# A change to a kernel

A Trainium2 kernel in raw Bass. Each change is traced through the code before it is run; then its result is given, and at the end why.

## The inputs

From the reference program:

~~~python
kernel_name = 'mk_vit_tower_cls_d1_tok_img1024_r4_2dd9b1'
~~~

The reference program's inputs, by name, type and shape:

~~~text
x: float32 [16, 3, 256, 256]
cls_tok: float32 [1, 1, 256]
L0_tok_scharr: float32 [2, 1, 3, 3]
L0_attn_W_qkv: float32 [256, 768]
L0_attn_W_out: float32 [256, 256]
L0_ffn_ln1_w: float32 [256]
L0_ffn_ln2_w: float32 [256]
L0_ffn_wqkv: float32 [384, 256]
L0_ffn_wo: float32 [256, 256]
L0_ffn_gate_w: float32 [8, 256]
L0_ffn_w13: float32 [8, 1024, 256]
L0_ffn_w2: float32 [8, 256, 512]
~~~

## The kernel

This version passes the check below. Parts that the changes do not touch are left out, as marked.

~~~python
from contextlib import ExitStack
import numpy as np
import concourse.bass as bass
from concourse import mybir
P = 128
ALU = mybir.AluOpType
ACT = mybir.ActivationFunctionType
AX = mybir.AxisListType
F32 = mybir.dt.float32
F32R = mybir.dt.float32r
BF16 = mybir.dt.bfloat16
I32 = mybir.dt.int32
U32 = mybir.dt.uint32
B, C3, HW = 16, 3, 256
D = 256
NT = HW // P
KT = D // P
NH, HD = 16, 16
NKV = 4
NE, FFN = 8, 512
FT = FFN // P
GRAY = (0.2989, 0.587, 0.114)
EPS = 1e-5
PAIRS = NH // 2
QC = P + 2
SC = QC + 2 * P + 2
KC = 2 * P + 2
TC = 3 * P
TOKENS = B * HW + 1
REGION = -(-(TOKENS + 2 * P) // P) * P
SLOTS = 2 * TOKENS
MT = -(-(SLOTS + NE * (P - 1)) // P)
MT += MT % 2
EPAIRS = (MT - 4) // 2
DUMP = NE * REGION
ITERS = B // 2
KV_HEADS = (NH, NKV)
K_TILES = (2, 1)
FIRST_OWN, BODY_OWN = 9, 54
RT = B * NT + 1
def constants():
# ... lines 42 to 49 left out
    def grow(ok):
        return np.where(ok, np.float32(0), neg)
# ... lines 52 to 63 left out
    ang = (pos[:, :, None] * inv[None, None, :]).astype(np.float32)
    rope = np.stack([np.cos(ang), np.sin(ang)], 1).astype(np.float32)
    prefix = np.concatenate([(k < m), np.ones((P, P))], 1).astype(np.float32)
    small = np.zeros((P, 256), np.float32)
# ... lines 68 to 75 left out
    return {"c_shift": shifts, "c_ident": ident, "c_masks": mask_s, "c_maskt": mask_t,
            "c_rope": rope, "c_prefix": prefix, "c_small": small}
def vit_tower(nc, x, cls_tok, scharr, wqkv1, wout1, ln1, ln2, wqkv2, wo2, gate, w13, w2,
              c_shift, c_ident, c_masks, c_maskt, c_rope, c_prefix, c_small, out):
    hs = nc.dram_tensor("hs", [DUMP + 2 * P, D], F32, kind="Internal").ap()
    ys = nc.dram_tensor("ys", [MT * P, D], F32, kind="Internal").ap()
    rs = nc.dram_tensor("rs", [B, P, NT * D], F32, kind="Internal").ap()
    qd = [nc.dram_tensor(f"qd{s}", [2, 2, P, 2 * P], F32, kind="Internal").ap() for s in range(2)]
    kd = [nc.dram_tensor(f"kd{s}", [2, 2, P, 2 * P], F32, kind="Internal").ap() for s in range(2)]
    sems = {}
    root = ExitStack()
    def sem(name):
        if name not in sems:
            sems[name] = root.enter_context(nc.semaphore(name))
        return sems[name]
    def sb(ctx, name, shape, dt=F32):
        return ctx.enter_context(nc.sbuf_tensor(name, shape, dt))
    with root:
# ... lines 94 to 100 left out
        unit = [root.enter_context(nc.psum_tensor(f"unit{n}", [P, 2, 512], F32)) for n in range(2)]
        bank = [unit[n // 2][:, n % 2] for n in range(4)]
        bank += [root.enter_context(nc.psum_tensor(f"bank{n}", [P, 512], F32))[:] for n in range(4, 8)]
        A = ExitStack()
# ... lines 105 to 108 left out
        mask_t = sb(A, "mask_t", [P, 2, TC], BF16)
        rope = sb(A, "rope", [P, 2, NT, 8])
        taps = sb(A, "taps", [P, 2, 3, 3])
        band = sb(A, "band", [P, 2, 3, P])
# ... lines 113 to 125 left out
        for s in range(2):
# ... lines 127 to 129 left out
            z.xin = sb(A, f"xin{s}", [P, NT, C3, HW])
            z.gray = sb(A, f"gray{s}", [P, NT, HW + 2])
            z.halo = sb(A, f"halo{s}", [6, NT, HW])
            z.h0 = sb(A, f"h0{s}", [P, NT, D])
            z.tmp = sb(A, f"tmp{s}", [P, NT, D])
            z.y = sb(A, f"y{s}", [P, NT, D])
            z.hn = sb(A, f"hn{s}", [P, NT, D])
            z.yT = sb(A, f"yT{s}", [P, KT, 2 * P])
            z.xn = z.hn
            z.res = sb(A, f"res{s}", [P, NT, D])
            z.qhl = sb(A, f"qhl{s}", [P, 2, 2, 2 * P], F32R)
            z.khl = sb(A, f"khl{s}", [P, 2, 2, 2 * P], F32R)
            z.v = [sb(A, f"v1{s}", [P, NT, NH, HD + 1]), sb(A, f"v2{s}", [P, NT, NKV, HD + 1])]
            z.qkv = sb(A, f"qkv{s}", [P, NT, 24, HD])
            z.rot = sb(A, f"rot{s}", [P, NT, 20, HD])
# ... lines 145 to 160 left out
            z.top = sb(A, f"top{s}", [P, NT, 8])
            z.idx = sb(A, f"idx{s}", [P, NT, 8], U32)
            z.oh = sb(A, f"oh{s}", [P, NT, 2, NE])
            z.pick = sb(A, f"pick{s}", [P, NT, NE], BF16)
            z.rk = sb(A, f"rk{s}", [P, NT, NE])
            z.rsel = sb(A, f"rsel{s}", [P, NT, 2, NE])
            z.ro = sb(A, f"ro{s}", [P, NT, 6])
            z.ew = sb(A, f"ew{s}", [P, NT, 2])
            z.posf = sb(A, f"posf{s}", [P, NT, 2])
            z.pos = sb(A, f"pos{s}", [P, NT, 2], I32)
            z.qst = sb(A, f"qst{s}", [P, NH, 2 * P], F32R)
            z.kst = [sb(A, f"kst0{s}", [P, NH, KC], F32R), sb(A, f"kst1{s}", [P, NKV, KC], F32R)]
        A.close()
        M = ExitStack()
        w13s = sb(M, "w13s", [P, KT, NE, 2 * FFN])
        w2s = sb(M, "w2s", [P, FT, NE, D])
        lnm = sb(M, "lnm", [P, KT])
        nt = sb(M, "nt", [P, NE])
        gt = sb(M, "gt", [P, NE, 33])
        start = sb(M, "start", [P, NE])
        over = sb(M, "over", [P, NE, MT])
        tile_e = sb(M, "tile_e", [P, MT])
        tile_s = sb(M, "tile_s", [P, MT])
        tile_l = sb(M, "tile_l", [P, MT])
        cap = sb(M, "cap", [P, MT])
        tile_i = sb(M, "tile_i", [P, 2, MT], I32)
        zrow = sb(M, "zrow", [P, D])
        zposf = sb(M, "zposf", [P, 2, NE])
        zpos = sb(M, "zpos", [P, 2, NE], I32)
        eqs = sb(M, "eqs", [P, RT * 2, NE])
        yposf = sb(M, "yposf", [P, RT, 2])
        ypos = sb(M, "ypos", [P, RT, 2], I32)
        xt = [sb(M, f"xt{n}", [P, D]) for n in range(2)]
        xT = [sb(M, f"xT{n}", [P, KT, P]) for n in range(2)]
        sg = [sb(M, f"sg{n}", [P, FFN]) for n in range(2)]
        gu = [sb(M, f"gu{n}", [P, FFN]) for n in range(2)]
        guT = [sb(M, f"guT{n}", [P, FT, P]) for n in range(2)]
        yo = [sb(M, f"yo{n}", [P, D]) for n in range(2)]
        fr = [sb(M, f"fr{n}", [P, NT, D]) for n in range(2)]
        fy = [sb(M, f"fy{n}", [P, NT, 2, D]) for n in range(2)]
        fw = [sb(M, f"fw{n}", [P, NT, 2]) for n in range(2)]
        fidx = [sb(M, f"fidx{n}", [P, NT, 2], I32) for n in range(2)]
        fo = [sb(M, f"fo{n}", [P, NT, D]) for n in range(2)]
        M.close()
        block = root.enter_context(nc.Block())
        FRONT = ["load", "gray", "conv", "sum1", "norm1", "tr_y1", "v1", "qk1"]
        ATTEND = [[f"s{n}{a}" for n in range(PAIRS)] + [f"mt{a}"] + [f"st{n}{a}" for n in range(PAIRS)] + [f"pv{a}"]
                  for a in range(2)]
        BETWEEN_MIDDLE = {0: ["o1"], 1: ["tr_o1"], 2: ["out1"], 3: ["norm2"], 4: ["hn"], 5: ["tr_y2"], 7: ["qkv2"],
                          8: ["rope"], 9: ["qk2"]}
        BETWEEN_BACK = {0: ["o2"], 1: ["tr_o2"], 2: ["out2"], 3: ["xn"], 4: ["tr_x"], 5: ["lgt"], 6: ["rank"],
                        7: ["scatter"]}
        BETWEEN_FRONT = {0: ["load"], 2: ["gray"], 3: ["conv"], 4: ["sum1"], 5: ["norm1"], 6: ["tr_y1"], 7: ["v1"],
                         8: ["qk1"]}
        assert sorted(sum(BETWEEN_FRONT.values(), [])) == sorted(FRONT)
        def run(ahead, s, a, others):
            mixed = []
            for n, stage in enumerate(ATTEND[a]):
                mixed.append((ahead, s, stage))
                for turns, steps in others:
                    mixed += [(turns, 1 - s, x) for x in steps.get(n, [])]
            return mixed
        BODY = (run(0, 1, 0, [(0, BETWEEN_MIDDLE)]) + run(0, 0, 1, [(0, BETWEEN_MIDDLE)])
                + run(0, 1, 1, [(0, BETWEEN_BACK), (1, BETWEEN_FRONT)])
                + run(1, 0, 0, [(0, BETWEEN_BACK), (1, BETWEEN_FRONT)]))
        FIRST = [(1, 0, x) for x in FRONT] + run(1, 0, 0, [(1, BETWEEN_FRONT)])
        LAST = [x for x in BODY if x[0] == 0]
        USES = {"conv": ["conv0", "conv1"], "tr_y1": ["tr_y1"], "qk1": ["q1", "k1"], "v1": ["v1"],
                "mt0": ["mt1"], "tr_o1": ["tr_o1"], "out1": ["out1"], "tr_y2": ["tr_y2"],
                "qkv2": ["qkv2a", "qkv2b"], "qk2": ["tr_q2", "tr_k2"], "mt1": ["mt2"], "tr_o2": ["tr_o2"],
                "out2": ["out2"], "tr_x": ["tr_x"], "lgt": ["lgt"], "rank": ["rank"]}
        class Part:
            def __init__(self, order, uses_before, own_before, turns):
                self.order = order
                self.uses = [(s, g) for _, s, stage in order for g in USES.get(stage, [])]
                self.uses_before, self.own_before = uses_before, own_before
                self.turns, self.place, self.i = turns, {}, 0
        first = Part(FIRST, 0, 0, 1)
        body = Part(BODY, len(first.uses), FIRST_OWN, ITERS - 1)
        last = Part(LAST, body.uses_before + body.turns * len(body.uses),
                    body.own_before + body.turns * BODY_OWN, 1)
        assert len(body.uses) % 2 == 0
        at = [first]
        def go_through(eng, stages):
            def steps(part, i):
                at[0] = part
                for ahead, s, stage in part.order:
                    if stage in stages:
                        stages[stage](i + ahead if ahead else i, s)
            steps(first, -1)
            with eng.Fori(0, ITERS - 1) as i:
                body.i = i
                steps(body, i)
            steps(last, ITERS - 1)
        def turn(n):
            return n * body.i if at[0] is body else 0
        def use_before(s, g):
            return at[0].uses_before + at[0].uses.index((s, g))
        def gbank(s, g):
            return bank[6 + use_before(s, g) % 2]
        def order_of(i, s, a):
            return i * 4 + 2 * a + s
        def wait_apart(eng, which, value, col):
            eng.wait_ge(which, value)
            if eng is pool_engine[0]:
                return eng.tensor_tensor(idle[:, col:col + 1], small[:, 0:1], small[:, 0:1], ALU.add)
            else:
                return eng.memset(idle[:, col:col + 1], 0.0)
        pool_engine = []
        def tile(t):
            return slice(t, t + 1) if isinstance(t, int) else bass.ds(t, 1)
        def wait_met(eng, which, value):
            if not (isinstance(value, int) and value <= 0):
                eng.wait_ge(which, value)
        def written(i, s, g):
            return sem("g_written"), turn(len(body.uses)) + use_before(s, g) + 1
        def read_sem(s, g):
            return sem(f"bank{6 + use_before(s, g) % 2}_read")
        def read(i, s, g):
            return read_sem(s, g), turn(len(body.uses) // 2) + use_before(s, g) // 2 + 1
        def g_free(pe, i, s, g):
            wait_met(pe, read_sem(s, g), turn(len(body.uses) // 2) + use_before(s, g) // 2)
        CLS = ["load", "shift_ok", "bn", "aggr", "var", "pow", "ln", "tr", "trc", "qkv", "kh", "kl", "vcopy",
               "kdma", "tro", "troc", "out", "res",
               "bn2", "aggr2", "var2", "pow2", "va2", "vb2", "pow2b", "y2", "hn2", "tr2", "tr2c", "qkv2", "qkv2c",
               "trk", "kh2", "kl2", "vcopy2", "kdma2", "tro2", "troc2", "out2", "x2", "res2",
               "bn3", "aggr3", "sq3", "var3", "pow3", "xn3", "tr3", "tr3c", "lgt", "lgtc",
               "max", "midx", "midf", "dif", "exp", "den", "w0", "w1", "oh0", "oh1", "cnt", "rank0", "pose", "posm",
               "posd", "posi", "scat"]
        def after(eng, name):
            eng.wait_ge(sem("cls"), CLS.index(name) + 1)
        def cstep(ins, name, check=[0]):
            ins.then_inc(sem("cls"), 1)
        Z = slots[0]
        @block.sync
        def _(sp):
            n_const = 0
            for dst, src in ((small[:], c_small), (ident[:], c_ident), (shift[:], c_shift), (rope[:], c_rope),
                             (w_qkv1[:], wqkv1), (w_out1[:], wout1), (w_qkv2[:], wqkv2), (w_out2[:], wo2),
                             (w_gate[:], gate), (lnw[:, 0], ln1), (lnw[:, 1], ln2),
# ... lines 301 to 315 left out
            for a in range(2):
# ... lines 317 to 321 left out
                for z in slots:
                    for part, row in ((0, 0), (1, 16), (0, 32), (1, 48)):
                        src = kd[a][part].rearrange("m (h d) q -> d (m h) q", d=HD)[:, 0:KV_HEADS[a], 0:2]
                        sp.dma_start(z.kst[a][row:row + 16, :, 0:2].bitcast(F32), src).then_inc(sem("kcls"), 16)
            def load(i, s):
                z = slots[s]
                wait_met(sp, sem("gray"), i * 2 + s - 1)
                for t in range(NT):
                    src = x[bass.ds(i * 2 + s, 1), :, t * P:(t + 1) * P, :].rearrange("o c p w -> p (o c) w")
                    sp.dma_start(z.xin[:, t], src).then_inc(sem(f"xin{s}"), 16)
            def halo(i, s):
                z = slots[s]
                sp.wait_ge(sem("gray"), i * 2 + s + 1)
                for dx in range(3):
                    sp.dma_start(z.halo[dx:dx + 1, 1], z.gray[P - 1:P, 0, dx:dx + HW]).then_inc(sem(f"halo{s}"), 16)
                    sp.dma_start(z.halo[3 + dx:4 + dx, 0], z.gray[0:1, 1, dx:dx + HW]).then_inc(sem(f"halo{s}"), 16)
            def stack(i, s, a):
                z = slots[s]
# ... lines 340 to 355 left out
            def maxrows(i, s, a):
                z = slots[s]
                sp.wait_ge(*read(i, s, f"mt{a + 1}"))
                for part in range(2):
                    sp.dma_start(z.qst[64 + part:65 + part].bitcast(F32), z.mT[part * NH:(part + 1) * NH])\
                        .then_inc(sem(f"mrow{a}{s}"), 16)
            def residual(i, s):
                z = slots[s]
                sp.wait_ge(sem("res"), i * 2 + s + 1)
                sp.dma_start(rs[bass.ds(i * 2 + s, 1)].rearrange("o p d -> p (o d)"),
                             z.res[:].rearrange("p t d -> p (t d)")).then_inc(sem(f"res_saved{s}"), 16)
            go_through(sp, {"load": load, "gray": halo, "qk1": lambda i, s: stack(i, s, 0),
                            "mt0": lambda i, s: maxrows(i, s, 0), "qk2": lambda i, s: stack(i, s, 1),
                            "mt1": lambda i, s: maxrows(i, s, 1), "xn": residual})
# ... lines 370 to 379 left out
            def tile_in(t, n):
                row = sp.value_load(tile_i[0:1, 1, t], min_val=0, max_val=DUMP - P)
                sp.dma_start(xt[n][:], hs[bass.ds(row, P), :]).then_inc(sem(f"xt{n}"), 16)
            def tile_out(t, n):
                sp.wait_ge(sem("yo"), t + 1)
                sp.dma_start(ys[bass.ds(t * P, P), :], yo[n][:]).then_inc(sem(f"ys{n}"), 16)
            def move(t, n, load=True):
                if load:
                    sp.wait_ge(sem("tr_e"), t + 2)
                    tile_in(tile(t + 3), 1 - n)
                tile_out(t - 1, 1 - n)
# ... lines 391 to 397 left out
            with sp.Fori(0, EPAIRS - 1) as j:
                move(j * 2 + 3, 1)
                move(j * 2 + 4, 0)
            move(MT - 3, 1, load=False)
            move(MT - 2, 0, load=False)
            move(MT - 1, 1, load=False)
            tile_out(MT - 1, 1)
            for n in range(2):
# ... lines 406 to 422 left out
        def _(pool):
            pool_engine.append(pool)
            pool.memset(edgew[:], 0.0).then_inc(sem("edgew_clear"), 1)
            for z in slots:
                pool.memset(z.gray[:], 0.0).then_inc(sem("cleared"), 1)
                pool.memset(z.halo[:], 0.0).then_inc(sem("cleared"), 1)
                pool.memset(z.v[0][:], 1.0).then_inc(sem("cleared"), 1)
# ... lines 430 to 442 left out
            def rsqrt(ins, outs, ready, done):
                pool.wait_ge(*ready)
                pool.tensor_tensor(outs, ins, small[:, 53:54].broadcast_to([P, ins.shape[1]]), ALU.pow).then_inc(*done)
# ... lines 446 to 451 left out
            for k in range(2):
                pool.indirect_dma_start(out=hs, out_offset=bass.IndirectOffsetOnAxis(ap=Z.pos[:, 0, k:k + 1], axis=0),
                                        in_=Z.xn[:, 0], in_offset=None).then_inc(sem(f"scat{k}"), 16)
            def rope_half(i, s):
                z = slots[s]
                pool.wait_ge(*read(i, s, "qkv2b"))
                x1, x2 = z.qkv[:, :, 0:20, 0:8], z.qkv[:, :, 0:20, 8:16]
                co = rope[:, 0].unsqueeze(2).broadcast_to([P, NT, 20, 8])
                si = rope[:, 1].unsqueeze(2).broadcast_to([P, NT, 20, 8])
                r2 = z.ra[:, 2].rearrange("p (t h d) -> p t h d", t=NT, h=20)
                r3 = z.ra[:, 3].rearrange("p (t h d) -> p t h d", t=NT, h=20)
# ... lines 463 to 467 left out
            def class_value(i, s, a):
                z = slots[s]
                pool.wait_ge(sem("pcls"), order_of(i, s, a) + 1)
                for t in range(NT):
                    pool.tensor_tensor(z.ocls[:, t], vc[a][:], z.pcls[:, t].unsqueeze(2).broadcast_to([P, NH, HD + 1]),
                                       ALU.mult).then_inc(sem("ocls"), 1)
            def scatter(i, s):
                z = slots[s]
                wait_apart(pool, sem("pos"), i * 2 + s + 1, 1)
                for t in range(NT):
                    for k in range(2):
                        pool.indirect_dma_start(
                            out=hs, out_offset=bass.IndirectOffsetOnAxis(ap=z.pos[:, t, k:k + 1], axis=0),
                            in_=z.xn[:, t], in_offset=None).then_inc(sem(f"scat{s}"), 16)
            go_through(pool, {
                "sum1": lambda i, s: rsqrt(slots[s].va[:], slots[s].rstd[:], (sem("va1"), i * 2 + s + 1), (sem("rstd1"), 1)),
                "out1": lambda i, s: rsqrt(slots[s].va[:], slots[s].rstd[:], (sem("va2"), i * 2 + s + 1), (sem("rstd2"), 1)),
                "norm2": lambda i, s: rsqrt(slots[s].vb[:], slots[s].rr[:], (sem("vb2"), i * 2 + s + 1), (sem("rr2"), 1)),
                "out2": lambda i, s: rsqrt(slots[s].va[:], slots[s].rr[:], (sem("va3"), i * 2 + s + 1), (sem("rr3"), 1)),
                "mt0": lambda i, s: class_value(i, s, 0), "mt1": lambda i, s: class_value(i, s, 1),
                "rope": rope_half, "scatter": scatter})
            pool.wait_ge(sem("zpos"), 1)
            for e in range(NE):
                for k in range(2):
                    pool.indirect_dma_start(out=hs, out_offset=bass.IndirectOffsetOnAxis(ap=zpos[:, k, e:e + 1], axis=0),
                                            in_=zrow[:], in_offset=None).then_inc(sem("zero"), 16)
            pool.wait_ge(sem("ys_all"), 16)
            def gather(s, t, k, done):
                pool.indirect_dma_start(out=fy[s][:, t, k], out_offset=None, in_=ys,
                                        in_offset=bass.IndirectOffsetOnAxis(ap=fidx[s][:, t, k:k + 1], axis=0))\
                    .then_inc(done, 16)
            with pool.Fori(0, ITERS) as i:
                for s in range(2):
                    pool.wait_ge(sem(f"idled{s}"), i + 1)
                    wait_apart(pool, sem(f"fidx{s}"), i + 1, 2 + s).then_inc(sem(f"idled{s}"), 1)
                    for t in range(NT):
                        for k in range(2):
                            gather(s, t, k, sem(f"fy{s}"))
            pool.wait_ge(sem("cls_fidx"), 1)
            for k in range(2):
                gather(0, 0, k, sem("cls_fy"))
        @block.scalar
        def _(act):
            act.wait_ge(sem("const"), 16 * 14)
            def ccopy(dst, src, name, before):
                after(act, before)
                act.activation(dst, src, ACT.Copy).then_inc(sem("cls"), 1)
            fb = bank[6]
            for (name, before) in (("trc", "tr"), ("troc", "tro"), ("tr2c", "tr2"), ("qkv2c", "qkv2"),
                                   ("troc2", "tro2"), ("tr3c", "tr3")):
                if name == "qkv2c":
                    ccopy(Z.qkv[:, 0], fb[:, 0:384], name, before)
                else:
                    ccopy(Z.yT[:, :, 0:P], fb[:, 0:2 * P], name, before)
            after(act, "dif")
            act.activation(Z.ew[:, 0, 0:1], Z.ew[:, 0, 0:1], ACT.Exp).then_inc(sem("cls"), 1)
            def edges(i, s):
                z = slots[s]
                act.wait_ge(*written(i, s, "conv0"))
                act.activation(z.h0[:], gbank(s, "conv0")[:], ACT.Abs, scale=0.5).then_inc(read_sem(s, "conv0"), 1)
                act.wait_ge(*written(i, s, "conv1"))
                act.activation(z.tmp[:], gbank(s, "conv1")[:], ACT.Abs, scale=0.5).then_inc(read_sem(s, "conv1"), 1)
            def take(i, s, g, dst, src, scale=1.0):
                act.wait_ge(*written(i, s, g))
                act.activation(dst, src, ACT.Copy, scale=scale).then_inc(read_sem(s, g), 1)
            def high(i, s, a, g, key, dst, src, scale):
                act.wait_ge(*written(i, s, g))
                act.activation(dst, src, ACT.Copy, scale=scale).then_inc(sem(f"{key}hi{a}"), 1)
            def class_weight(i, s, a):
                z = slots[s]
                take(i, s, f"mt{a + 1}", z.mT[:], gbank(s, f"mt{a + 1}")[0:32, 0:2 * P])
                act.wait_ge(sem("dcls"), order_of(i, s, a) + 1)
                act.activation(z.pcls[:], z.pcls[:], ACT.Exp).then_inc(sem("pcls"), 1)
            def exponentials(i, s, a, p):
                act.wait_ge(sem("st"), order_of(i, s, a) * PAIRS + p + 1)
                wait_met(act, sem("pv"), order_of(i, s, a) * PAIRS + p - 1)
                act.activation(prob[p % 2][:], unit[p % 2][:, :, 0:TC], ACT.Exp).then_inc(sem("exp"), 1)
            def full(s, g):
                return gbank(s, g)[:].rearrange("p (k q) -> p k q", k=2)
            def high1(i, s):
                high(i, s, 0, "q1", "q", slots[s].qhl[:, 0], full(s, "q1"), 0.25)
                high(i, s, 0, "k1", "k", slots[s].khl[:, 0], full(s, "k1"), 1.0)
            def values1(i, s):
                act.wait_ge(*written(i, s, "v1"))
                for t in range(NT):
                    ins = act.activation(slots[s].v[0][:, t, :, 0:HD],
                                         full(s, "v1")[:, t].rearrange("p (h d) -> p h d", h=NH), ACT.Copy)
                ins.then_inc(read_sem(s, "v1"), 1)
            def rows2(i, s):
                for t, g in enumerate(("qkv2a", "qkv2b")):
                    take(i, s, g, slots[s].qkv[:, t].rearrange("p h d -> p (h d)"), gbank(s, g)[:, 0:384])
            def high2(i, s):
                high(i, s, 1, "tr_q2", "q", slots[s].qhl[:, 0], full(s, "tr_q2"), 0.25)
                high(i, s, 1, "tr_k2", "k", slots[s].khl[0:64, 0, 0], gbank(s, "tr_k2")[0:64, 0:256], 1.0)
            def second_share(i, s):
                z = slots[s]
                act.wait_ge(sem("dtop"), i * 2 + s + 1)
                act.activation(z.ew[:, :, 0], z.ew[:, :, 0], ACT.Exp).then_inc(sem("etop"), 1)
            share = {"conv": edges, "qk1": high1, "v1": values1, "qkv2": rows2, "qk2": high2, "lgt": second_share}
            for g in ("tr_y1", "tr_o1", "tr_y2", "tr_o2", "tr_x"):
                share[g] = lambda i, s, g=g: take(i, s, g, slots[s].yT[:], full(s, g))
            for a in range(2):
                share[f"mt{a}"] = lambda i, s, a=a: class_weight(i, s, a)
                for n in range(PAIRS):
                    share[f"st{n}{a}"] = lambda i, s, a=a, n=n: exponentials(i, s, a, n)
            go_through(act, share)
            def expert_copy_in(t, n):
                act.wait_ge(sem("tr_e"), t + 1)
                act.activation(xT[n][:], bank[0][:, 0:2 * P], ACT.Copy).then_inc(sem("xT"), 1)
            def expert_hidden_T(t, n):
                act.wait_ge(sem("tr_g"), t + 1)
                act.activation(guT[n][:], bank[6][:], ACT.Copy).then_inc(sem("guT"), 1)
            def expert_silu(t, n):
                act.wait_ge(sem("up"), t + 1)
                act.activation(sg[n][:], bank[2 + 2 * n][:], ACT.Silu).then_inc(sem("silu"), 1)
            def expert_step(t, n, ahead=True):
                expert_hidden_T(t - 1, 1 - n)
                expert_silu(t, n)
                if ahead:
                    expert_copy_in(t + 1, 1 - n)
# ... lines 588 to 598 left out
        def _(pe):
            pe.wait_ge(sem("const"), 16 * 14)
            def transpose_blocks(dst, src, cols):
                return pe.transpose(dst, src, ident[:])
            def cmm(name, before, groups):
                after(pe, before)
                for dst, pairs in groups:
                    for n, (lt, rh) in enumerate(pairs):
                        ins = pe.matmul(dst, lt, rh, start=(n == 0), stop=(n == len(pairs) - 1))
                ins.then_inc(sem("cls"), 1)
            def ctr(name, before, src, cols=(P, P)):
                after(pe, before)
                for n, c in enumerate(cols):
                    ins = pe.transpose(fb[0:c, n * P:(n + 1) * P], src[:, n * P:n * P + c], ident[:])
                ins.then_inc(sem("cls"), 1)
# ... lines 614 to 621 left out
            cmm("out", "troc", [(fc[:, 0:D], [(fk[k], w_out1[:, k]) for k in range(KT)])])
            ctr("tr2", "hn2", Z.hn[:, 0])
            pe.wait_ge(sem("scaled_w"), 1)
            cmm("qkv2", "tr2c", [(fb[:, 0:384], [(fk[k], w_qkv2[:, k]) for k in range(KT)])])
            after(pe, "qkv2c")
            pe.transpose(fd[0:64, 0:P], Z.qkv[:, 0, 16:20, :].rearrange("p h d -> p (h d)"), ident[:])\
                .then_inc(sem("cls"), 1)
            ctr("tro2", "kdma2", Z.tmp[:, 0])
            cmm("out2", "troc2", [(fc[:, 0:D], [(fk[k], w_out2[:, k]) for k in range(KT)])])
            ctr("tr3", "xn3", Z.xn[:, 0])
            cmm("lgt", "tr3c", [(fc[:, 0:NE], [(fk[k], w_gate[:, k]) for k in range(KT)])])
            after(pe, "scat")
            pe.wait_ge(sem("masks"), 3)
# ... lines 635 to 637 left out
            pe.wait_ge(sem("cleared"), 20)
            def conv(i, s):
                z = slots[s]
                for f in range(2):
                    g_free(pe, i, s, f"conv{f}")
                    if f == 0:
                        pe.wait_ge(sem("gray"), i * 2 + s + 1)
                    for dx in range(3):
                        pe.matmul(gbank(s, f"conv{f}")[:], band[:, f, dx], z.gray[:, :, dx:dx + HW],
                                  start=(dx == 0), stop=False)
                    if f == 0:
                        pe.wait_ge(sem(f"halo{s}"), 16 * 6 * (i + 1))
                    pe.matmul(gbank(s, f"conv{f}")[:], edgew[:, f], z.halo[:], start=False, stop=True)\
                        .then_inc(sem("g_written"), 1)
            def tr(i, s, g, src, ready):
                g_free(pe, i, s, g)
                pe.wait_ge(sem(ready), i * 2 + s + 1)
                for k in range(KT):
                    for t in range(NT):
                        c = k * 2 * P + t * P
                        ins = pe.transpose(gbank(s, g)[:, c:c + P], src[:, t, k * P:(k + 1) * P], ident[:])
                ins.then_inc(sem("g_written"), 1)
            def project_T(i, s, g, w, c0):
                g_free(pe, i, s, g)
                for m in range(2):
                    for k in range(KT):
                        ins = pe.matmul(gbank(s, g)[:, m * 2 * P:(m + 1) * 2 * P],
                                        w[:, k, c0 + m * P:c0 + (m + 1) * P], slots[s].yT[:, k],
                                        start=(k == 0), stop=(k == KT - 1))
                ins.then_inc(sem("g_written"), 1)
            def project(i, s, g, w, c0):
                g_free(pe, i, s, g)
                for t in range(NT):
                    for k in range(KT):
                        ins = pe.matmul(gbank(s, g)[:, t * D:(t + 1) * D], slots[s].yT[:, k, t * P:(t + 1) * P],
                                        w[:, k, c0:c0 + D], start=(k == 0), stop=(k == KT - 1))
                ins.then_inc(sem("g_written"), 1)
# ... lines 675 to 694 left out
            def maxima_T(i, s, a):
                z = slots[s]
                g_free(pe, i, s, f"mt{a + 1}")
                pe.wait_ge(sem("nm"), order_of(i, s, a) + 1)
                for t in range(NT):
                    ins = pe.transpose(gbank(s, f"mt{a + 1}")[0:32, t * P:(t + 1) * P],
                                       z.nm[:, t].rearrange("p a h -> p (a h)").bitcast(F32), ident[:])
                ins.then_inc(sem("g_written"), 1)
            def values(i, s, a, p):
                z = slots[s]
                rep = (1, NH // NKV)[a]
                pe.wait_ge(sem("exp"), order_of(i, s, a) * PAIRS + p + 1)
                for u in range(2):
                    h = 2 * p + u
                    w = prob[p % 2][:, u]
                    c = slice(h * (HD + 1), (h + 1) * (HD + 1))
                    pe.matmul(bank[4][:, c], w[:, 0:P], z.v[a][:, 0, h // rep], start=True, stop=True)
                    pe.matmul(bank[5][:, c], w[:, P:2 * P], z.v[a][:, 0, h // rep], start=True, stop=False)
                    ins = pe.matmul(bank[5][:, c], w[:, 2 * P:TC], z.v[a][:, 1, h // rep], start=False, stop=True)
                ins.then_inc(sem("pv"), 1)
# ... lines 715 to 739 left out
            def project_qkv2(i, s):
                for t, g in enumerate(("qkv2a", "qkv2b")):
                    if t == 0:
                        pe.wait_ge(*read(i, s, "tr_y2"))
                    g_free(pe, i, s, g)
                    for k in range(KT):
                        ins = pe.matmul(gbank(s, g)[:, 0:384], slots[s].yT[:, k, t * P:(t + 1) * P], w_qkv2[:, k],
                                        start=(k == 0), stop=(k == KT - 1))
                    ins.then_inc(sem("g_written"), 1)
# ... lines 749 to 759 left out
                ins.then_inc(sem("g_written"), 1)
                for t in range(NT):
                    ins = pe.transpose(gbank(s, "tr_k2")[0:64, t * P:(t + 1) * P], rot[:, t, D:D + 64], ident[:])
                ins.then_inc(sem("g_written"), 1)
            def project_v1(i, s):
                pe.wait_ge(*read(i, s, "tr_y1"))
                project(i, s, "v1", w_qkv1, 2 * D)
            def project_qk1(i, s):
                project_T(i, s, "q1", w_qkv1, 0)
                project_T(i, s, "k1", w_qkv1, D)
            def project_out(i, s, a):
                pe.wait_ge(*read(i, s, f"tr_o{a + 1}"))
                project(i, s, f"out{a + 1}", (w_out1, w_out2)[a], 0)
            def logits(i, s):
                pe.wait_ge(*read(i, s, "tr_x"))
                g_free(pe, i, s, "lgt")
                for t in range(NT):
                    for k in range(KT):
                        ins = pe.matmul(gbank(s, "lgt")[:, t * NE:(t + 1) * NE],
                                        slots[s].yT[:, k, t * P:(t + 1) * P], w_gate[:, k],
                                        start=(k == 0), stop=(k == KT - 1))
                ins.then_inc(sem("g_written"), 1)
            def ranks(i, s):
                z = slots[s]
                g_free(pe, i, s, "rank")
                pe.wait_ge(sem("pick"), i * 2 + s + 1)
                gb = gbank(s, "rank")
                pe.matmul(gb[:, 0:NE], prefix[:, 0], z.pick[:, 0], start=True, stop=True)
                for c in (1, 2):
                    pe.matmul(gb[:, c * NE:(c + 1) * NE], prefix[:, c - 1], z.pick[:, 1], start=True, stop=False)
                    ins = pe.matmul(gb[:, c * NE:(c + 1) * NE], prefix[:, 1], z.pick[:, 0], start=False, stop=True)
                ins.then_inc(sem("g_written"), 1)
# ... lines 792 to 809 left out
            def expert_of(t):
                return pe.value_load(tile_i[0:1, 0, t], min_val=0, max_val=NE - 1)
            def turn_tokens(t, n, buffer_use):
                pe.wait_ge(sem(f"xt{n}"), 16 * buffer_use)
                for k in range(KT):
                    ins = pe.transpose(bank[0][:, k * P:(k + 1) * P], xt[n][:, k * P:(k + 1) * P], ident[:])
                ins.then_inc(sem("tr_e"), 1)
            def up(t, n):
                e = expert_of(tile(t))
                pe.wait_ge(sem("xT"), t + 1)
                for half in range(2):
                    for k in range(KT):
                        ins = pe.matmul(bank[2 + 2 * n + half][:], xT[n][:, k],
                                        w13s[:, k, bass.ds(e, 1), half * FFN:(half + 1) * FFN],
                                        start=(k == 0), stop=(k == KT - 1))
                ins.then_inc(sem("up"), 1)
            def turn_hidden(t, n):
                pe.wait_ge(sem("gu"), t + 1)
                for f in range(FT):
                    ins = pe.transpose(bank[6][:, f * P:(f + 1) * P], gu[n][:, f * P:(f + 1) * P], ident[:])
                ins.then_inc(sem("tr_g"), 1)
            def down(t, n):
                e = expert_of(tile(t))
                pe.wait_ge(sem("guT"), t + 1)
                for f in range(FT):
                    ins = pe.matmul(bank[(1, 7)[n]][:, 0:D], guT[n][:, f], w2s[:, f, bass.ds(e, 1), :],
                                    start=(f == 0), stop=(f == FT - 1))
                ins.then_inc(sem("down"), 1)
            def expert_step(t, n, buffer_use):
                turn_hidden(t - 1, 1 - n)
                up(t, n)
                if buffer_use is not None:
                    turn_tokens(t + 1, 1 - n, buffer_use)
                down(t - 1, 1 - n)
# ... lines 844 to 855 left out
        def _(dve):
            dve.wait_ge(sem("const"), 16 * 14)
            chain = [0]
            def link(ins):
                chain[0] += 1
                ins.then_inc(sem("dve_chain"), 1)
                dve.wait_ge(sem("dve_chain"), chain[0])
# ... lines 863 to 885 left out
            def d(name, f, *args, **kw):
                dve.wait_ge(c, CLS.index(name))
                f(*args, **kw).then_inc(c, 1)
            def cstats(x, n):
                d("bn" + n, dve.bn_stats, Z.bn[:, 0], x)
                d("aggr" + n, dve.bn_aggr, Z.st[:, 0], Z.bn[:, 0])
# ... lines 892 to 900 left out
            d("res", dve.tensor_tensor, Z.h0[:, 0], Z.h0[:, 0], bank[7][:, 0:D], ALU.add)
# ... lines 902 to 942 left out
            def made(s, name):
                at[0].place[s, name] = len(at[0].place) + 1
                return sem("vector_own"), 1
            def own(i, s, name):
                return sem("vector_own"), turn(BODY_OWN) + at[0].own_before + at[0].place[s, name]
            def gray(i, s):
                z = slots[s]
                dve.wait_ge(sem(f"xin{s}"), 32 * (i + 1))
                g = z.gray[:, :, 1:HW + 1]
                wait_met(dve, sem(f"halo{s}"), 96 * i)
                dve.tensor_scalar(g, z.xin[:, :, 0], GRAY[0], None, ALU.mult).then_inc(*made(s, "g1"))
                dve.wait_ge(*own(i, s, "g1"))
                dve.scalar_tensor_tensor(out=g, in0=z.xin[:, :, 1], scalar=GRAY[1], in1=g, op0=ALU.mult,
                                         op1=ALU.add).then_inc(*made(s, "g2"))
                dve.wait_ge(*own(i, s, "g2"))
                dve.scalar_tensor_tensor(out=g, in0=z.xin[:, :, 2], scalar=GRAY[2], in1=g, op0=ALU.mult,
                                         op1=ALU.add).then_inc(sem("gray"), 1)
            def stats(i, s, n, x, ready):
                z = slots[s]
                dve.wait_ge(*ready)
                for t in range(NT):
                    ins = dve.bn_stats(z.bn[:, t], x[:, t])
                ins.then_inc(*made(s, f"bn{n}"))
                wait_apart(dve, *own(i, s, f"bn{n}"), 0)
                for t in range(NT):
                    ins = dve.bn_aggr(z.st[:, t], z.bn[:, t])
                ins.then_inc(*made(s, f"st_{n}"))
                dve.wait_ge(*own(i, s, f"st_{n}"))
            def lowpart(i, s, a, g, key, dst, src, hi, scale):
                dve.wait_ge(sem(f"{key}hi{a}"), i * 2 + s + 1)
                dve.scalar_tensor_tensor(out=dst, in0=src, scalar=scale, in1=hi.bitcast(F32), op0=ALU.mult,
                                         op1=ALU.subtract).then_inc(read_sem(s, g), 1)
            def full(s, g):
                return gbank(s, g)[:].rearrange("p (k q) -> p k q", k=2)
# ... lines 977 to 993 left out
            def outputs(i, s, a):
# ... lines 995 to 1004 left out
                dve.tensor_tensor(z.tmp[:].rearrange("p t (h d) -> p t h d", h=NH), z.osum[:, :, :, 0:HD],
                                  z.rden[:].unsqueeze(3).broadcast_to([P, NT, NH, HD]), ALU.mult)\
                    .then_inc(sem(f"on{a}"), 1)
            def sum1(i, s):
                z = slots[s]
                dve.wait_ge(*read(i, s, "conv0"))
                dve.wait_ge(*read(i, s, "conv1"))
                dve.tensor_tensor(z.h0[:], z.h0[:], z.tmp[:], ALU.add).then_inc(sem("h0"), 1)
                stats(i, s, 1, z.h0, (sem("h0"), i * 2 + s + 1))
                dve.tensor_scalar(z.va[:], z.st[:, :, 1], EPS, None, ALU.add).then_inc(sem("va1"), 1)
            def norm1(i, s):
                z = slots[s]
                dve.wait_ge(sem("rstd1"), i * 2 + s + 1)
                for t in range(NT):
                    ins = dve.tensor_scalar(z.y[:, t], z.h0[:, t], z.st[:, t, 0:1], z.rstd[:, t:t + 1],
                                            ALU.subtract, ALU.mult)
                ins.then_inc(sem("ln1"), 1)
            def low1(i, s):
                z = slots[s]
                lowpart(i, s, 0, "q1", "q", z.qhl[:, 1], full(s, "q1"), z.qhl[:, 0], 0.25)
                lowpart(i, s, 0, "k1", "k", z.khl[:, 1], full(s, "k1"), z.khl[:, 0], 1.0)
            def sum2(i, s):
                z = slots[s]
                dve.wait_ge(*written(i, s, "out1"))
                dve.tensor_tensor(z.h0[:], z.h0[:], full(s, "out1"), ALU.add).then_inc(read_sem(s, "out1"), 1)
                stats(i, s, 2, z.h0, read(i, s, "out1"))
                dve.tensor_scalar(z.va[:], z.st[:, :, 1], EPS, None, ALU.add).then_inc(sem("va2"), 1)
            def norm2(i, s):
                z = slots[s]
                dve.wait_ge(sem("rstd2"), i * 2 + s + 1)
                dve.tensor_tensor(z.vb[:], z.rstd[:], z.rstd[:], ALU.mult).then_inc(*made(s, "vr"))
                for t in range(NT):
                    ins = dve.tensor_scalar(z.y[:, t], z.h0[:, t], z.st[:, t, 0:1], z.rstd[:, t:t + 1],
                                            ALU.subtract, ALU.mult)
                ins.then_inc(*made(s, "y2"))
                dve.wait_ge(*own(i, s, "vr"))
                dve.tensor_tensor(z.vb[:], z.vb[:], z.st[:, :, 1], ALU.mult).then_inc(*made(s, "vs"))
                dve.wait_ge(*own(i, s, "vs"))
                dve.tensor_scalar(z.vb[:], z.vb[:], EPS, None, ALU.add).then_inc(sem("vb2"), 1)
            def norm3(i, s):
                z = slots[s]
                dve.wait_ge(*own(i, s, "y2"))
                dve.wait_ge(sem("rr2"), i * 2 + s + 1)
                dve.wait_ge(sem(f"scat{s}"), 64 * i + 16)
                for t in range(NT):
                    ins = dve.tensor_scalar(z.hn[:, t], z.y[:, t], z.rr[:, t:t + 1], None, ALU.mult)
                ins.then_inc(sem("hn"), 1)
            def rope_first(i, s):
                z = slots[s]
                dve.wait_ge(*read(i, s, "qkv2b"))
                x1, x2 = z.qkv[:, :, 0:20, 0:8], z.qkv[:, :, 0:20, 8:16]
                co = rope[:, 0].unsqueeze(2).broadcast_to([P, NT, 20, 8])
                si = rope[:, 1].unsqueeze(2).broadcast_to([P, NT, 20, 8])
                r0 = z.ra[:, 0].rearrange("p (t h d) -> p t h d", t=NT, h=20)
                r1 = z.ra[:, 1].rearrange("p (t h d) -> p t h d", t=NT, h=20)
                dve.tensor_tensor(r0, x1, co, ALU.mult).then_inc(sem("rope_v"), 1)
                dve.tensor_tensor(r1, x2, si, ALU.mult).then_inc(sem("rope_v"), 1)
                dve.wait_ge(sem("rope_v"), (i * 2 + s) * 3 + 2)
                dve.tensor_tensor(z.rot[:, :, :, 0:8], r0, r1, ALU.subtract).then_inc(sem("rope_v"), 1)
            def low2(i, s):
                z = slots[s]
                lowpart(i, s, 1, "tr_q2", "q", z.qhl[:, 1], full(s, "tr_q2"), z.qhl[:, 0], 0.25)
                lowpart(i, s, 1, "tr_k2", "k", z.khl[0:64, 1, 0], gbank(s, "tr_k2")[0:64, 0:256],
                        z.khl[0:64, 0, 0], 1.0)
            def sum3(i, s):
                z = slots[s]
                dve.wait_ge(*written(i, s, "out2"))
                dve.tensor_tensor(z.y[:], z.y[:], full(s, "out2"), ALU.add).then_inc(read_sem(s, "out2"), 1)
                stats(i, s, 3, z.y, read(i, s, "out2"))
                dve.tensor_tensor(z.vb[:], z.st[:, :, 0], z.st[:, :, 0], ALU.mult).then_inc(*made(s, "ms"))
                dve.wait_ge(*own(i, s, "ms"))
                dve.scalar_tensor_tensor(out=z.va[:], in0=z.vb[:], scalar=EPS, in1=z.st[:, :, 1], op0=ALU.add,
                                         op1=ALU.add).then_inc(sem("va3"), 1)
                dve.wait_ge(sem(f"res_saved{s}"), 16 * i + 1)
                dve.tensor_tensor(z.res[:], z.y[:], z.h0[:], ALU.add).then_inc(sem("res"), 1)
            def norm4(i, s):
                z = slots[s]
                dve.wait_ge(sem("rr3"), i * 2 + s + 1)
                for t in range(NT):
                    ins = dve.tensor_scalar(z.xn[:, t], z.y[:, t], z.rr[:, t:t + 1], None, ALU.mult)
                ins.then_inc(sem("xn"), 1)
            def choose(i, s):
                z = slots[s]
                dve.wait_ge(*written(i, s, "lgt"))
                dve.tensor_copy(z.lg[:], gbank(s, "lgt")[:, 0:NT * NE].rearrange("p (t e) -> p t e", t=NT))\
                    .then_inc(read_sem(s, "lgt"), 1)
                wait_apart(dve, *read(i, s, "lgt"), 0)
                for t in range(NT):
                    ins = dve.max(z.top[:, t], z.lg[:, t])
# ... lines 1094 to 1108 left out
                dve.tensor_tensor(z.pick[:], z.oh[:, :, 0], z.oh[:, :, 1], ALU.add).then_inc(sem("pick"), 1)
            def rank(i, s):
                z = slots[s]
                dve.wait_ge(sem("etop"), i * 2 + s + 1)
# ... lines 1113 to 1116 left out
                dve.tensor_tensor(z.ro[:, :, 5], z.ew[:, :, 0], z.ro[:, :, 4], ALU.mult).then_inc(*made(s, "w1"))
                dve.wait_ge(*written(i, s, "rank"))
                gb = gbank(s, "rank")
                dve.tensor_tensor(z.rk[:], gb[:, 0:2 * NE].rearrange("p (t e) -> p t e", t=NT),
                                  counts[:].unsqueeze(1).broadcast_to([P, NT, NE]), ALU.add)\
                    .then_inc(*made(s, "rk"))
                dve.wait_ge(*own(i, s, "rk"))
                dve.tensor_tensor(counts[:], counts[:], gb[:, 2 * NE:3 * NE], ALU.add).then_inc(read_sem(s, "rank"), 1)
                dve.tensor_tensor(z.rsel[:], z.oh[:], z.rk[:].unsqueeze(2).broadcast_to([P, NT, 2, NE]), ALU.mult)\
                    .then_inc(*made(s, "rsel"))
                dve.wait_ge(*own(i, s, "rsel"))
                dve.tensor_reduce(z.ro[:, :, 2:4], z.rsel[:], AX.X, ALU.add).then_inc(*made(s, "ro_r"))
                dve.wait_ge(*own(i, s, "ro_r"))
                dve.wait_ge(*read(i, s, "rank"))
                dve.wait_ge(*own(i, s, "w1"))
                dve.scalar_tensor_tensor(out=z.posf[:], in0=z.ro[:, :, 0:2], scalar=float(REGION), in1=z.ro[:, :, 2:4],
# ... lines 1133 to 1189 left out
            def hidden(t, n):
                dve.wait_ge(sem("silu"), t + 1)
                dve.tensor_tensor(gu[n][:], sg[n][:], bank[3 + 2 * n][:], ALU.mult).then_inc(sem("gu"), 1)
            def expert_out(t, n, stored=None):
                dve.wait_ge(sem("down"), t + 1)
                if stored is not None:
                    dve.wait_ge(sem(f"ys{n}"), 16 * stored)
                dve.tensor_copy(yo[n][:], bank[(1, 7)[n]][:, 0:D]).then_inc(sem("yo"), 1)
# ... lines 1198 to 1209 left out
            expert_out(MT - 1, 1, EPAIRS + 1)
            def combine(s, t, dst, res, tag, count):
                dve.scalar_tensor_tensor(out=dst, in0=fy[s][:, t, 0], scalar=fw[s][:, t, 0:1], in1=res,
                                         op0=ALU.mult, op1=ALU.add).then_inc(sem(tag), 1)
                dve.wait_ge(sem(tag), count)
                return dve.scalar_tensor_tensor(out=dst, in0=fy[s][:, t, 1], scalar=fw[s][:, t, 1:2], in1=dst,
                                                op0=ALU.mult, op1=ALU.add)
# ... lines 1217 to 1237 left out
def kernel(**inputs):
# ... lines 1239 to 1242 left out
    def rows(a, k):
        return np.ascontiguousarray(a.reshape(k, P, -1).transpose(1, 0, 2))
# ... lines 1245 to 1257 left out
    for name, a in arrays.items():
        a = np.ascontiguousarray(a)
        in_map[f"in_{name}"] = a
        args.append(nc.dram_tensor(f"in_{name}", a.shape, _mybir.dt.from_np(a.dtype), kind="ExternalInput").ap())
    args.append(nc.dram_tensor("out_0", (B, HW + 1, D), _mybir.dt.float32, kind="ExternalOutput").ap())
# ... lines 1263 to 1266 left out
~~~

## The check

Each version is built for the chip and then run in the instruction-level simulator with its race detector on. The run must end, and the outputs must be finite and agree with the reference within bounds. A version can fail by a data race, a semaphore race, a deadlock, NaN or inf, wrong values, a read of memory that it has not written, or a refusal by the build. The simulator fills memory that was never written with NaN and refuses most reads of bytes that still belong to an earlier tile. The race detector takes semaphore waits and drains, with what follows from them, as order. Queue order serves between TensorE's matmuls and transposes, except in the row-tile case below; on another engine it does not order a compute instruction's write after an earlier compute instruction's read, whatever the distance. It also counts as data races, when nothing orders them, two engines on one PSUM bank and 32-partition quadrant, reads included; two matmuls from different row tiles of one tiling mode into one bank and quadrant; and two Pool instructions in which different Q7 cores both read or both write the same 16 partitions, the cores being counted from each operand's start partition. A wait on an engine's compute instruction covers its earlier compute instructions. Most reads of SBUF or PSUM bytes last written under another tensor's name are refused, padding included.

## Change 1, to the kernel above

~~~diff
--- before.py
+++ after.py
@@ -203,16 +203,13 @@
         fo = [sb(M, f"fo{n}", [P, NT, D]) for n in range(2)]
         M.close()
         block = root.enter_context(nc.Block())
-        FRONT = ["load", "gray", "conv", "sum1", "norm1", "tr_y1", "v1", "qk1"]
+        FRONT = ["gray", "conv", "sum1", "norm1", "tr_y1", "v1", "qk1"]
         ATTEND = [[f"s{n}{a}" for n in range(PAIRS)] + [f"mt{a}"] + [f"st{n}{a}" for n in range(PAIRS)] + [f"pv{a}"]
                   for a in range(2)]
-        BETWEEN_MIDDLE = {0: ["o1"], 1: ["tr_o1"], 2: ["out1"], 3: ["norm2"], 4: ["hn"], 5: ["tr_y2"], 7: ["qkv2"],
-                          8: ["rope"], 9: ["qk2"]}
-        BETWEEN_BACK = {0: ["o2"], 1: ["tr_o2"], 2: ["out2"], 3: ["xn"], 4: ["tr_x"], 5: ["lgt"], 6: ["rank"],
-                        7: ["scatter"]}
-        BETWEEN_FRONT = {0: ["load"], 2: ["gray"], 3: ["conv"], 4: ["sum1"], 5: ["norm1"], 6: ["tr_y1"], 7: ["v1"],
-                         8: ["qk1"]}
-        assert sorted(sum(BETWEEN_FRONT.values(), [])) == sorted(FRONT)
+        BETWEEN_MIDDLE = {0: ["o1"], 1: ["tr_o1"], 2: ["out1"], 3: ["norm2"], 4: ["hn"], 5: ["tr_y2"], 7: ["qkv2"], 8: ["rope"], 9: ["qk2"]}
+        BETWEEN_BACK = {0: ["o2"], 1: ["tr_o2"], 2: ["out2"], 3: ["xn"], 4: ["tr_x"], 5: ["lgt"], 9: ["rank"], 11: ["scatter"]}
+        BETWEEN_FRONT = {1: ["gray"], 3: ["conv"], 4: ["sum1"], 5: ["norm1"], 6: ["tr_y1"], 7: ["v1"], 8: ["qk1"]}
+        LOAD_NEXT = {12: ["load"]}
         def run(ahead, s, a, others):
             mixed = []
             for n, stage in enumerate(ATTEND[a]):
@@ -220,10 +217,12 @@
                 for turns, steps in others:
                     mixed += [(turns, 1 - s, x) for x in steps.get(n, [])]
             return mixed
-        BODY = (run(0, 1, 0, [(0, BETWEEN_MIDDLE)]) + run(0, 0, 1, [(0, BETWEEN_MIDDLE)])
+        BODY = (run(0, 1, 0, [(0, BETWEEN_MIDDLE), (1, LOAD_NEXT)])
+                + run(0, 0, 1, [(0, BETWEEN_MIDDLE), (1, LOAD_NEXT)])
                 + run(0, 1, 1, [(0, BETWEEN_BACK), (1, BETWEEN_FRONT)])
                 + run(1, 0, 0, [(0, BETWEEN_BACK), (1, BETWEEN_FRONT)]))
-        FIRST = [(1, 0, x) for x in FRONT] + run(1, 0, 0, [(1, BETWEEN_FRONT)])
+        FIRST = ([(1, 0, "load"), (1, 1, "load")] + [(1, 0, x) for x in FRONT]
+                 + run(1, 0, 0, [(1, BETWEEN_FRONT)]))
         LAST = [x for x in BODY if x[0] == 0]
         USES = {"conv": ["conv0", "conv1"], "tr_y1": ["tr_y1"], "qk1": ["q1", "k1"], "v1": ["v1"],
                 "mt0": ["mt1"], "tr_o1": ["tr_o1"], "out1": ["out1"], "tr_y2": ["tr_y2"],
@@ -524,6 +523,7 @@
             def edges(i, s):
                 z = slots[s]
                 act.wait_ge(*written(i, s, "conv0"))
+                wait_met(act, sem("res"), i * 2 + s - 1)
                 act.activation(z.h0[:], gbank(s, "conv0")[:], ACT.Abs, scale=0.5).then_inc(read_sem(s, "conv0"), 1)
                 act.wait_ge(*written(i, s, "conv1"))
                 act.activation(z.tmp[:], gbank(s, "conv1")[:], ACT.Abs, scale=0.5).then_inc(read_sem(s, "conv1"), 1)
~~~

### Trace

1. Hunks in order.
- Stage tables: "load" leaves FRONT and BETWEEN_FRONT; gray moves from index 2 to 1; rank moves from 6 to 9 and scatter from 7 to 11; an assert goes; LOAD_NEXT appears at index 12. This touches xin, gray, halo, banks 6/7 and `g_written`, `bank6_read`, `bank7_read`, `vector_own`, `pos`, `scat`.
- BODY and FIRST: loads go into the first two runs of BODY and to the head of FIRST.
- `edges`: ACT waits `sem("res"), i * 2 + s - 1` before writing z.h0.

2. The schedule. ATTEND has 18 entries: s0..s7 at 0–7, mt at 8, st0..st7 at 9–16, pv at 17, so index 12 is st3. `run(0, 1, 0, ...)` adds (1, 0, "load") and `run(0, 0, 1, ...)` adds (1, 1, "load"). Body turn i therefore loads (i+1, 0), then (i+1, 1). FIRST calls with i = -1 and ahead 1, so both loads are for image pair 0. LAST keeps only ahead 0 and so has no load. With i = 0..6 in the body, pairs 0..7 are each loaded once and the largest image index is 15. The counts match.

3. May the earlier load overwrite xin still in use? `wait_met(sp, sem("gray"), i * 2 + s - 1)`: load(0,0) has -1 and load(0,1) has 0, both skipped, and nothing has read xin yet. load(1,0) waits for 1, which is gray(0,0); load(1,1) waits for 2, which is gray(0,1). load(7,1) waits for 14, which is gray(6,1). The increment sits on the last of three Vector reads of xin, so it covers all three. Each load has two DMAs, and gray waits `32 * (i + 1)`: 32, 64, and 256 at pair 7. Full multiples are awaited, as the Trainium skill's DMA page asks, and the next load on that semaphore is issued only after the gray that waited. Closed.

4. Can SP stall at a load? The gray values it awaits belong to fronts that were traced in FIRST or the preceding turn's runs 3 and 4. All precede it in every queue, so the wait does not point forward. gray(i+1,0) in run 3 needs the load from run 1; gray(i+1,1) in run 4 needs the load from run 2. Both are already issued. No cycle.

5. Gray at index 1 now precedes out2 at index 2 for the same slot. What did gray's old place order? PE conv waits `sem("gray")`; ACT edges waits conv0 written and overwrites z.h0. DVE's sum3 ends with `dve.tensor_tensor(z.res[:], z.y[:], z.h0[:], ALU.add)`, a read of h0. Formerly gray followed that read on DVE, so gray's increment covered it. Now it does not: conv1's bank wait reaches only the out2 read increment, which precedes res. The added wait must carry the order.

6. Its value: edges(i+1, s) waits 2(i+1)+s-1 = 2i+s+1. sum3(i, s) raises `res` to 2i+s+1, slot 0 then slot 1. At pair 1: slot 0 waits 1, slot 1 waits 2; at pair 7: 13 and 14. In FIRST the values are -1 and 0, skipped; there gray still comes after the class-token work on DVE. The class step named "res" increments semaphore `cls`, not `res`, so the count is not shifted in the printed lines. The h0 hazard is closed by that wait.

7. z.tmp is written by the second activation of edges. It is last read by the tr_o2 transposes. The res wait follows sum3's wait on out2 written, a later PE instruction than tr_o2, so the order follows. Closed.

8. Does the added wait deadlock? sum3 needs out2 from PE, its own steps, and `res_saved` from the preceding turn. PE places out2 before conv, and DVE places sum3 at index 2. Neither needs edges(i+1). Before sum3, DVE has gray at 1, which needs xin and old halo only. The wait resolves.

9. z.gray rewritten by the earlier gray(i+1, s): readers are halo DMAs and conv(i, s). `wait_met(dve, sem(f"halo{s}"), 96 * i)` covers the former: at pair 1 it asks 96, six DMAs of 16. DVE has passed sum1(i, s), which waited conv1 read by ACT, itself after conv1 written; conv's matmuls are done. z.halo is rewritten after this gray, so it is ordered too. Closed.

10. Did other front buffers rely on the old gray place? z.bn, z.st and z.va are rewritten by sum1 at 4, after norm4 at 3 waited `rr3`; Pool has then read va, whose increment follows the st reads. z.y is rewritten by norm1 at 5, after choose waited lgt, which follows tr_x, which follows xn. That order is unchanged. z.yT is rewritten by tr_y1's copy after PE has finished lgt. Closed.

11. Bank rotation with rank later. In run 3 the uses are tr_o2, out2, conv0, conv1, tr_x, lgt, tr_y1, v1, mt2, q1, k1, rank. Counts per part are unchanged, and every engine computes the bank from the same list. rank takes q1's bank; `g_free` waits q1's read increment, which lowpart gives on DVE after ACT's `qhi0`. k1 waits mt2's read, which class_weight gives first, ahead of its dcls wait. v1 waits lgt's read by choose. ACT and DVE finish on a bank before PE enters it, so no PSUM collision appears. The next use, run 4's tr_o2, waits k1's read.

12. Can PE hang at rank behind st0? It needs `pick` from choose (index 5) and low1 (index 8) on DVE, and high1 on ACT, all earlier and independent of st1 onwards. DVE rank needs etop from ACT's lgt stage. The left-out parts of rank, choose and scores_T cannot be traced, but they keep their bodies.

13. `vector_own`: `made` assigns places in traced order and the total of made calls is unchanged, so 9 and 54 still hold as far as printed. choose and rank of one slot are in the same part, so lookups succeed.

14. Scatter at 11, rank at 9. Pool now does class_value at 8 first; that waits on ACT and not on pos. Scatter waits pos 2i+s+1, with slot order kept. z.xn is z.hn, and its next writer norm3(i+1) waits `scat{s}` at 64(i+1)+16, the class part plus four DMAs per turn. z.pos is rewritten later on DVE, behind that same wait. z.pick and z.oh are reused only after this rank's waits. Closed.

15. In LAST, run 4 keeps slot 1's back steps alone, still ending rank then scatter; the phase boundary sees the same final counts. No buffer grows and no operand form is new.

16. The riskiest new order is ACT's write of z.h0 against DVE's res read, closed by `wait_met(act, sem("res"), i * 2 + s - 1)`. No fault was found; the residual risk lies in left-out lines. The forecast is a pass.

Verdict before the run: it passes the check (chance of passing: 89 in 100).

### Result

The version passed the check.

## Why change 1 passed

A near version failed with a data race:

~~~text
RaceCondition: Single-core race (core 0)
WRITE(h00) without proper synchronization with prior op READ(h00) which is DVE instruction #254, but this WRITE is only synchronized with DVE instructions through #242.
Prior Instruction I-4707 : DVE TensorTensor wait:S[res_saved0]>=R[DVE_tmp_4704] out=[dt.float32@res0_set:[[512, 128], [1, 512]]] in=[dt.float32@y0_set:[[512, 128], [1, 512]], dt.float32@h00_set:[[512, 128], [1, 512]]] op=AluOpType.add  update:S[res]++1
[cut]
~~~

From that version to this one:

~~~diff
--- before.py
+++ after.py
@@ -207,5 +207,5 @@
         ATTEND = [[f"s{n}{a}" for n in range(PAIRS)] + [f"mt{a}"] + [f"st{n}{a}" for n in range(PAIRS)] + [f"pv{a}"]
                   for a in range(2)]
-        BETWEEN_MIDDLE = {0: ["o1"], 2: ["tr_o1"], 3: ["out1"], 4: ["norm2"], 5: ["hn"], 6: ["tr_y2"], 7: ["qkv2"], 8: ["rope"], 9: ["qk2"]}
+        BETWEEN_MIDDLE = {0: ["o1"], 1: ["tr_o1"], 2: ["out1"], 3: ["norm2"], 4: ["hn"], 5: ["tr_y2"], 7: ["qkv2"], 8: ["rope"], 9: ["qk2"]}
         BETWEEN_BACK = {0: ["o2"], 1: ["tr_o2"], 2: ["out2"], 3: ["xn"], 4: ["tr_x"], 5: ["lgt"], 9: ["rank"], 11: ["scatter"]}
         BETWEEN_FRONT = {1: ["gray"], 3: ["conv"], 4: ["sum1"], 5: ["norm1"], 6: ["tr_y1"], 7: ["v1"], 8: ["qk1"]}
@@ -524,4 +524,5 @@
                 z = slots[s]
                 act.wait_ge(*written(i, s, "conv0"))
+                wait_met(act, sem("res"), i * 2 + s - 1)
                 act.activation(z.h0[:], gbank(s, "conv0")[:], ACT.Abs, scale=0.5).then_inc(read_sem(s, "conv0"), 1)
                 act.wait_ge(*written(i, s, "conv1"))
~~~

The weakest place is z.h0. With "gray" at index 1 of BETWEEN_FRONT and "out2" at index 2 of BETWEEN_BACK, the Vector engine issues gray before sum3, so gray's increment no longer covers sum3's closing read `dve.tensor_tensor(z.res[:], z.y[:], z.h0[:], ALU.add)`. Conv0 waits for gray and for a bank last used by tr_o2; neither follows that read. In the starting kernel both stages stood at index 2 with the back steps first, so gray came after the read and carried the order.

Here `wait_met(act, sem("res"), i * 2 + s - 1)` carries it. For edges(i+1, s) the value is 2i+s+1, exactly what sum3(i, s) raises.

The near version lacks that line. Its message names the prior read, I-4707, which reads h00 and updates `res`, and says the write is ordered only through Vector instruction #242, not #254. The writer is cut off; likely it is the ACT write in edges. The other differing line, BETWEEN_MIDDLE, moves steps that do not order this pair.

The deciding rule comes from the code and the message: a write must wait on something that follows another engine's earlier read. On a chip the engines are ordered only by semaphores, by the Trainium skill's architecture page, so ACT could overwrite h0 too early (not run).

The trace in hindsight. The forecast was right. Step 5 found the lost order on z.h0 and step 6 closed it with correct values: 1 and 2 at pair 1, 13 and 14 at pair 7. Recounted: ATTEND has 18 entries, run 3 has 12 bank uses, rank shares q1's bank, k1 shares mt2's, and the halo wait at pair 1 is 96.

Step 6 rests partly on the left-out definition of `c` for the class "res" step. Steps 12 and 13 rest on left-out parts of choose, rank and the Vector stage table. The pass settles for the simulator their doubts about the own-step counts, the bank order and hangs.

To carry over. When a stage is moved ahead of another on one engine, list the reads that its semaphore increment used to cover, and check that each later overwrite by another engine gets a wait whose value follows those reads.
